# A change to a kernel

A Trainium2 kernel in Tile for eight cores. Each change is traced through the code before it is run; then its result is given, and at the end why.

## The inputs

From the reference program:

~~~python
kernel_name = 'mk_sandwich_d1_jaxref_r4_da796e'
~~~

The reference program's inputs, by name, type and shape, before any split over the cores:

~~~text
L0_attn_x: bfloat16 [8, 512, 512]
L0_attn_w_attn: bfloat16 [512, 1536]
L0_attn_b_attn: bfloat16 [1536]
L0_attn_w_proj: bfloat16 [512, 512]
L0_attn_b_proj: bfloat16 [512]
L0_ffn_w_fc: bfloat16 [2048, 512]
L0_ffn_w_proj: bfloat16 [512, 2048]
~~~

## The kernel

This version passes the check below.

~~~python
from contextlib import ExitStack
from concourse import mybir, bass
from concourse.libnrt import PhysicalAddress, get_dma_mask_from_physical, logical_to_physical_core_id
BF = mybir.dt.bfloat16
F32 = mybir.dt.float32
I32 = mybir.dt.int32
ACT = mybir.ActivationFunctionType
ALU = mybir.AluOpType
AX = mybir.AxisListType
ET = mybir.EngineType
T, E, H, HD, F = 512, 512, 16, 32, 2048
NT = T // 128
NE = E // 128
BUSY = (ET.PE, ET.Activation, ET.DVE, ET.Pool)
GROUPS = [list(range(8))]
ROOT_E = 22.625
V_SCALE = ROOT_E / E ** 0.5
def input_shard_spec():
    a = ("core_a", "core_b", "hbm")
    return {
        "L0_attn_x": (a, None, None),
        "L0_ffn_w_fc": (a, None),
        "L0_ffn_w_proj": (None, a),
    }
def kernel(tc, ins, outs):
    nc = tc.nc
    out = outs[0]
    V, S, G, PE = nc.vector, nc.scalar, nc.gpsimd, nc.tensor
    with ExitStack() as es:
        sb = es.enter_context(tc.sbuf_pool(name="sb", bufs=1))
        wk = es.enter_context(tc.sbuf_pool(name="wk", bufs=3))
        ps = es.enter_context(tc.psum_pool(name="ps", bufs=1))
        xin = ins["L0_attn_x"][0].rearrange("(i p) e -> p i e", p=128)
        wa = ins["L0_attn_w_attn"].rearrange("(c p) (w e) -> p c w e", p=128, w=3)
        x = [sb.tile([128, E], BF, name=f"x{i}") for i in range(NT)]
        wqk = [sb.tile([128, NE, 2, 256], BF, name=f"wqk{k}") for k in range(2)]
        wfc = sb.tile([128, 2, E], BF, name="wfc")
        wpj = sb.tile([128, NE, 256], BF, name="wpj")
        wv = sb.tile([128, NE, E], BF, name="wv")
        wo = sb.tile([128, NE, E], BF, name="wo")
        nc.sync.dma_start(out=x[0][:], in_=xin[:, 0, :])
        nc.scalar.dma_start(out=x[1][:], in_=xin[:, 1, :])
        nc.sync.dma_start(out=wqk[0][:, :, 0, :], in_=wa[:, :, 0, 0:256])
        nc.scalar.dma_start(out=wqk[0][:, :, 1, :], in_=wa[:, :, 1, 0:256])
        nc.sync.dma_start(out=wfc[:], in_=ins["L0_ffn_w_fc"].rearrange("(q p) d -> p q d", p=128))
        nc.sync.dma_start(out=wpj[:], in_=ins["L0_ffn_w_proj"].rearrange("(c p) h -> p c h", p=128))
        nc.sync.dma_start(out=wv[:], in_=wa[:, :, 2, :])
        nc.sync.dma_start(out=x[2][:], in_=xin[:, 2, :])
        nc.sync.dma_start(out=x[3][:], in_=xin[:, 3, :])
        nc.sync.dma_start(out=wqk[1][:, :, 0, :], in_=wa[:, :, 0, 256:512])
        nc.sync.dma_start(out=wqk[1][:, :, 1, :], in_=wa[:, :, 1, 256:512])
        nc.sync.dma_start(out=wo[:], in_=ins["L0_attn_w_proj"].rearrange("(c p) e -> p c e", p=128))
        ba = ins["L0_attn_b_attn"]
        bv = sb.tile([128, E], BF, name="bv")
        bqk_r = sb.tile([8, 128], BF, name="bqk_r")
        bo = sb.tile([1, E], BF, name="bo")
        es.enter_context(tc.manual_schedule(engines={ET.PE, ET.Activation, ET.DVE, ET.Pool}))
        wsrc = sb.tile([128, 512], BF, name="wsrc")
        V.memset(wsrc[:], 0.0)
        ident = sb.tile([128, 128], BF, name="ident")
        G.memset(ident[:], 0.0)
        G.affine_select(ident[:], ident[:], [[-1, 128]], ALU.not_equal, 1.0, base=0, channel_multiplier=1)
        nhalf = sb.tile([128, 8], F32, name="nhalf")
        G.memset(nhalf[:], -0.5)
        G.dma_start(out=bqk_r[:], in_=ba[0:1024].rearrange("(g p) -> g p", p=128))
        ones_f = sb.tile([128, 128], F32, name="ones_f")
        ones_b = sb.tile([128, 128], BF, name="ones_b")
        vaug = sb.tile([128, NT, H, HD + 1], BF, name="vaug")
        hT = [sb.tile([128, 16, 128], BF, name=f"hT{j}") for j in range(NT)]
        warm = ps.tile([128, 512], F32, name="warm", tag="mm", bufs=2)
        for _ in range(10):
            PE.matmul(warm[:], lhsT=wsrc[:, 0:128], rhs=wsrc[:], start=True, stop=True)
        def rsqrt(dst, src):
            G.tensor_tensor(dst, src, nhalf[:, 0:src.shape[-1]], ALU.pow)
        def transpose4(src4):
            t = ps.tile([128, 4, 128], BF, name="tp", tag="av", bufs=2)
            for c in range(4):
                PE.transpose(t[:, c, :], src4(c), ident[:])
            return t
        xnT = sb.tile([128, NE, T], BF, name="xnT")
        mv = sb.tile([128, NT, 2], F32, name="mv1")
        ve = sb.tile([128, NT], F32, name="ve1")
        r1 = [sb.tile([128, 1], F32, name=f"r1_{k}") for k in range(NT)]
        sums = sb.tile([128, 2], F32, name="sums")
        junk = sb.tile([128, 1024], BF, name="junk")
        xn = {}
        def ln_stats(i):
            st = wk.tile([128, 6], F32, name="st")
            V.bn_stats(st[:], x[i][:])
            V.bn_aggr(mv[:, i, :], st[:])
            V.tensor_scalar(ve[:, i:i + 1], mv[:, i, 1:2], 1e-5, None, ALU.add)
            rsqrt(r1[i][:], ve[:, i:i + 1])
        def ln_stats_act(i):
            S.activation(junk[:, 0:E], x[i][:], ACT.Copy, accum_out=sums[:, 0:1])
            S.activation(junk[:, 0:E], x[i][:], ACT.Square, accum_out=sums[:, 1:2])
        def ln_stats_act2(i):
            V.tensor_scalar(mv[:, i, 0:1], sums[:, 0:1], 1.0 / E, None, ALU.mult)
            m2 = wk.tile([128, 1], F32, name="m2")
            V.scalar_tensor_tensor(m2[:], mv[:, i, 0:1], 1.0, mv[:, i, 0:1], ALU.mult, ALU.mult)
            V.tensor_scalar(mv[:, i, 1:2], sums[:, 1:2], 1.0 / E, 1e-5, ALU.mult, ALU.add)
            V.tensor_tensor(ve[:, i:i + 1], mv[:, i, 1:2], m2[:], ALU.subtract)
            rsqrt(r1[i][:], ve[:, i:i + 1])
        def ln_apply(i):
            xn[i] = wk.tile([128, E], BF, name="xn", bufs=4)
            V.tensor_scalar(xn[i][:], x[i][:], mv[:, i, 0:1], r1[i][:], ALU.subtract, ALU.mult)
        def x_T(i, copy):
            t = transpose4(lambda c: xn[i][:, c * 128:(c + 1) * 128])
            copy(xnT[:, :, i * 128:(i + 1) * 128], t[:])
        def v_proj(i):
            p = ps.tile([128, E], F32, name="mm", tag="mm", bufs=2)
            for c in range(NE):
                PE.matmul(p[:], lhsT=xnT[:, c, i * 128:(i + 1) * 128], rhs=wv[:, c, :], start=c == 0, stop=c == NE - 1)
            V.scalar_tensor_tensor(vaug[:, i, :, 0:HD], p[:].rearrange("p (h d) -> p h d", d=HD), V_SCALE,
                                   bv[:].rearrange("p (h d) -> p h d", d=HD), ALU.mult, ALU.add)
        asum = sb.tile([128, 2], F32, name="asum")
        every_s = sb.tile([128, 8, 2], F32, name="every_s")
        bqk = sb.tile([128, 4, 2], F32, name="bqk")
        w1r = sb.tile([128, NE, 256], BF, name="w1r")
        w2r = sb.tile([128, 2, E], BF, name="w2r")
        ln_stats_act(1)
        ln_stats(0)
        ln_stats_act2(1)
        ln_apply(0)
        ln_apply(1)
        G.dma_start(out=bv[:], in_=ba[1024:1536].partition_broadcast(128))
        G.dma_start(out=bo[:], in_=ins["L0_attn_b_proj"][:].rearrange("(o e) -> o e", o=1))
        G.memset(vaug[:, :, :, HD:HD + 1], ROOT_E)
        G.memset(ones_f[:], 1.0)
        G.memset(ones_b[:], 1.0)
        x_T(0, S.copy)
        x_T(1, S.copy)
        tb = ps.tile([128, 8], BF, name="tb", tag="mm", bufs=2)
        PE.transpose(tb[:], bqk_r[:], ident[0:8, 0:8])
        V.tensor_copy(bqk[:], tb[:].rearrange("p (w g) -> p g w", w=2))
        S.activation(junk[:], wfc[:].rearrange("p c o -> p (c o)"), ACT.Abs, accum_out=asum[:, 0:1])
        S.activation(junk[:], wpj[:].rearrange("p c o -> p (c o)"), ACT.Abs, accum_out=asum[:, 1:2])
        with tc.collective(replica_groups=GROUPS, shared_outs=[every_s[:]], sems=1) as cc:
            cc.remote_dma_broadcast_einops(every_s[:], asum[:], remote_sem=cc.sems[0], repeat="R p f -> S p R f")
            cc.wait_inc(cc.sems[0], 16, acquire=[every_s[:]])
        qk = [sb.tile([128, 4, 2, 256], BF, name=f"qk{k}") for k in range(2)]
        O = [sb.tile([128, 2, E], BF, name=f"O{j}") for j in range(2)]
        ri_all = sb.tile([128, 16, 2, 2], F32, name="ri_all")
        def qk_proj(half, g):
            p = ps.tile([128, 2, 256], F32, name="mm", tag="mm", bufs=2)
            for which in range(2):
                w = wqk[g // 2][:, :, which, (g % 2) * 128:(g % 2 + 1) * 128]
                for c in range(NE):
                    PE.matmul(p[:, which, :], lhsT=w[:, c, :], rhs=xnT[:, c, half * 256:half * 256 + 256], start=c == 0, stop=c == NE - 1)
            V.tensor_tensor(qk[half][:, g], p[:], bqk[:, g, :].unsqueeze(2).to_broadcast([128, 2, 256]), ALU.add)
        class Unit:
            def __init__(self, g, pr, half):
                self.g, self.pr, self.half = g, pr, half
                self.q0 = half * 256
                tiles = [(i, max(self.q0, i * 128)) for i in range(2 * half + 2)]
                self.chunks = [tiles] if half == 0 else [tiles[0:2], tiles[2:4]]
                self.pt = {}
            def scores(self, n):
                g, pr, q0 = self.g, self.pr, self.q0
                ch = self.chunks[n]
                sc = ps.tile([128, 2, 512], F32, name="sc", tag="sc", bufs=2)
                p = wk.tile([128, 2, 512], BF, name="pt", bufs=6)
                off = 0
                for i, t0 in ch:
                    w = q0 + 256 - t0
                    for hh in range(2):
                        a = 32 * (2 * pr + hh)
                        PE.matmul(sc[:, hh, off:off + w], lhsT=qk[i // 2][a:a + 32, g, 1, (i % 2) * 128:(i % 2 + 1) * 128],
                                  rhs=qk[self.half][a:a + 32, g, 0, t0 - q0:256], start=True, stop=True, tile_position=(a, 0))
                    self.pt[i] = (p, off, t0)
                    off += w
                S.activation(p[:, :, 0:off], sc[:, :, 0:off], ACT.Exp)
                for i, t0 in ch:
                    if i * 128 >= q0:
                        o = self.pt[i][1]
                        G.affine_select(p[:, :, o:o + 128], p[:, :, o:o + 128], [[0, 2], [1, 128]], ALU.is_ge, 0.0, base=0, channel_multiplier=-1)
            def values(self):
                g, pr, half = self.g, self.pr, self.half
                bank = ps.tile([128, 512], F32, name="av", tag="av", bufs=2)
                av = bank[:, 0:4 * HD + 4].rearrange("p (j h d) -> p j h d", j=2, h=2)
                for _ in range(2):
                    PE.matmul(bank[:, 256:512], lhsT=wsrc[:, 0:128], rhs=wsrc[:, 0:256], start=True, stop=True)
                for jj in range(2):
                    j = 2 * half + jj
                    for hh in range(2):
                        for i in range(j + 1):
                            p, o, t0 = self.pt[i]
                            o += j * 128 - t0
                            PE.matmul(av[:, jj, hh, :], lhsT=p[:, hh, o:o + 128], rhs=vaug[:, i, 4 * g + 2 * pr + hh, :], start=i == 0, stop=i == j)
                ri = ri_all[:, half * 8 + 2 * g + pr]
                V.reciprocal(ri, av[:, :, :, HD])
                c0 = 128 * g + 64 * pr
                V.tensor_tensor(O[half][:, :, c0:c0 + 64].rearrange("p j (h d) -> p j h d", d=HD), av[:, :, :, 0:HD],
                                ri.unsqueeze(3).to_broadcast([128, 2, 2, HD]), ALU.mult)
        cnt = sb.tile([128, 1], F32, name="cnt")
        flag = sb.tile([1, 1], I32, name="flag")
        def count_safe():
            lo = wk.tile([128, 64], F32, name="lo", bufs=1)
            f = ri_all[:].rearrange("p u j h -> p (u j h)")
            V.tensor_scalar(lo[:], f, 2.0 ** -60, None, ALU.is_gt)
            V.scalar_tensor_tensor(lo[:], f, 2.0 ** 60, lo[:], ALU.is_lt, ALU.mult, accum_out=cnt[:])
        def set_flag():
            n = ps.tile([1, 1], F32, name="n", tag="av", bufs=2)
            PE.matmul(n[:], lhsT=cnt[:], rhs=ones_f[:, 0:1], start=True, stop=True)
            V.tensor_scalar(flag[:], n[:], 64.0 * 128 + 0.5, None, ALU.is_lt)
        def attention_true_max():
            for h in range(H):
                g, a = h // 4, 32 * (h % 4)
                for j in range(NT):
                    w = (j + 1) * 128
                    sc = ps.tile([128, 2, 512], F32, name="sc", tag="sc", bufs=2)
                    for i in range(j + 1):
                        PE.matmul(sc[:, 0, i * 128:(i + 1) * 128], lhsT=qk[j // 2][a:a + 32, g, 0, (j % 2) * 128:(j % 2 + 1) * 128],
                                  rhs=qk[i // 2][a:a + 32, g, 1, (i % 2) * 128:(i % 2 + 1) * 128], start=True, stop=True, tile_position=(a, 0))
                    s = wk.tile([128, E], F32, name="zz", bufs=2)
                    V.tensor_copy(s[:, 0:w], sc[:, 0, 0:w])
                    G.affine_select(s[:, w - 128:w], s[:, w - 128:w], [[-1, 128]], ALU.is_ge, -3e38, base=0, channel_multiplier=1)
                    nm = wk.tile([128, 1], F32, name="nmu")
                    V.tensor_reduce(nm[:], s[:, 0:w], axis=AX.X, op=ALU.max)
                    V.tensor_scalar(nm[:], nm[:], -1.0, None, ALU.mult)
                    p = wk.tile([128, 2, 512], BF, name="pt", bufs=6)
                    S.activation(p[:, 0, 0:w], s[:, 0:w], ACT.Exp, bias=nm[:])
                    t = ps.tile([128, 4, 128], BF, name="tp", tag="av", bufs=2)
                    for i in range(j + 1):
                        PE.transpose(t[:, i, :], p[:, 0, i * 128:(i + 1) * 128], ident[:])
                    V.tensor_copy(p[:, 1, 0:w], t[:].rearrange("p i t -> p (i t)")[:, 0:w])
                    av = ps.tile([128, HD + 1], F32, name="av1", tag="av", bufs=2)
                    for i in range(j + 1):
                        PE.matmul(av[:], lhsT=p[:, 1, i * 128:(i + 1) * 128], rhs=vaug[:, i, h, :], start=i == 0, stop=i == j)
                    ri = wk.tile([128, 1], F32, name="mu2")
                    V.reciprocal(ri[:], av[:, HD:HD + 1])
                    V.tensor_scalar(O[j // 2][:, j % 2, h * HD:(h + 1) * HD], av[:, 0:HD], ri[:], None, ALU.mult)
        gam = sb.tile([128, 2], F32, name="gam")
        thr = sb.tile([128, 2], F32, name="thr")
        nthr = sb.tile([128, 2], F32, name="nthr")
        w1m = sb.tile([128, 1024], BF, name="w1m")
        w2m = sb.tile([128, 1024], BF, name="w2m")
        csm = sb.tile([128, 4], F32, name="csm")
        w1T = sb.tile([128, 8, 1024], BF, name="w1T")
        w2T = sb.tile([128, 8, 1024], BF, name="w2T")
        cs8 = sb.tile([128, 8, 4], F32, name="cs8")
        csb = sb.tile([128, E], F32, name="csb")
        def w_transposes(n):
            if n < 2:
                t = transpose4(lambda c: wfc[:, n, c * 128:(c + 1) * 128])
                V.tensor_copy(w1r[:, :, n * 128:(n + 1) * 128], t[:])
            else:
                q = n - 2
                t = transpose4(lambda c: wpj[:, c, q * 128:(q + 1) * 128])
                V.tensor_copy(w2r[:, q, :].rearrange("p (c o) -> p c o", o=128), t[:])
        def gammas():
            tot = sb.tile([128, 2], F32, name="tot")
            V.tensor_reduce(tot[:], every_s[:].rearrange("p r f -> p f r"), axis=AX.X, op=ALU.add)
            pg = ps.tile([128, 2], F32, name="pg", tag="av", bufs=2)
            PE.matmul(pg[:], lhsT=ones_f[:], rhs=tot[:], start=True, stop=True)
            V.tensor_scalar(gam[:], pg[:], 1.0 / (F * E), None, ALU.mult)
            V.tensor_scalar(thr[:], gam[:], 1e-6, 0.5, ALU.add, ALU.mult)
            V.tensor_scalar(nthr[:], thr[:], -1.0, None, ALU.mult)
        def ternary(k, src, dst):
            f = src[:].rearrange("p c o -> p (c o)")
            lt = wk.tile([128, 1024], BF, name="lt", bufs=1)
            V.tensor_scalar(lt[:], f, nthr[:, k:k + 1], None, ALU.is_lt)
            V.scalar_tensor_tensor(dst[:], f, thr[:, k:k + 1], lt[:], ALU.is_gt, ALU.subtract)
        def my_colsum():
            pc = ps.tile([128, 4], F32, name="pc", tag="av", bufs=2)
            for c in range(4):
                for q in range(2):
                    PE.matmul(pc[:, c:c + 1], lhsT=w2m[:, q * 512 + c * 128:q * 512 + c * 128 + 128], rhs=ones_b[:, 0:1], start=q == 0, stop=q == 1)
            V.tensor_copy(csm[:], pc[:])
        def colsum():
            cs = sb.tile([128, 4], F32, name="cs")
            V.tensor_reduce(cs[:], cs8[:].rearrange("p r c -> p c r"), axis=AX.X, op=ALU.add)
            dg = sb.tile([128, 4, 128], F32, name="dg")
            pcs = ps.tile([128, E], F32, name="pcs", tag="mm", bufs=2)
            for c in range(4):
                V.tensor_scalar(dg[:, c, :], ident[:], cs[:, c:c + 1], None, ALU.mult)
                PE.matmul(pcs[:, c * 128:(c + 1) * 128], lhsT=ones_f[:], rhs=dg[:, c, :], start=True, stop=True)
            V.tensor_copy(csb[:], pcs[:])
        x1 = [sb.tile([128, E], F32, name=f"x1_{j}") for j in range(NT)]
        mr = [sb.tile([128, 1], F32, name=f"mr{j}") for j in range(NT)]
        x2 = [sb.tile([128, E], BF, name=f"x2_{j}") for j in range(NT)]
        x2T = [sb.tile([128, NE, 128], BF, name=f"x2T{j}") for j in range(NT)]
        def stats(src):
            st = wk.tile([128, 6], F32, name="st")
            V.bn_stats(st[:], src)
            m = wk.tile([128, 2], F32, name="m")
            V.bn_aggr(m[:], st[:])
            return m
        def bridge(j, tag="mm"):
            t = transpose4(lambda c: O[j // 2][:, j % 2, c * 128:(c + 1) * 128])
            oT = wk.tile([128, NE, 128], BF, name="oT")
            V.tensor_copy(oT[:], t[:])
            yield
            p = ps.tile([128, E], F32, name="mm", tag=tag, bufs=2)
            for c in range(NE):
                PE.matmul(p[:], lhsT=oT[:, c, :], rhs=wo[:, c, :], start=c == 0, stop=False)
            PE.matmul(p[:], lhsT=ones_b[0:1, :], rhs=bo[:], start=False, stop=True)
            m = stats(p[:])
            v = wk.tile([128, 1], F32, name="v")
            V.tensor_scalar(v[:], m[:, 1:2], 1e-5, None, ALU.add)
            r = wk.tile([128, 1], F32, name="r")
            rsqrt(r[:], v[:])
            yield
            V.scalar_tensor_tensor(x1[j][:], p[:], r[:], x[j][:], ALU.mult, ALU.add)
            V.tensor_tensor(mr[j][:], m[:, 0:1], r[:], ALU.mult)
            m = stats(x1[j][:])
            v = wk.tile([128, 1], F32, name="v")
            V.tensor_scalar(v[:], m[:, 1:2], 1.0 + 1e-6, 1e-11, ALU.mult, ALU.add)
            r = wk.tile([128, 1], F32, name="r")
            rsqrt(r[:], v[:])
            yield
            V.tensor_scalar(x2[j][:], x1[j][:], m[:, 0:1], r[:], ALU.subtract, ALU.mult)
            yield
            t = transpose4(lambda c: x2[j][:, c * 128:(c + 1) * 128])
            V.tensor_copy(x2T[j][:], t[:])
            yield
        w1v = w1T[:].rearrange("p r (c q o) -> p r c q o", c=NE, q=2)
        w2v = w2T[:].rearrange("p r (q o) -> p r q o", q=2)
        res = [sb.tile([128, E], BF, name=f"res{j}") for j in range(NT)]
        h2 = {}
        def ffn1(j, half):
            if half == 0 and j not in h2:
                h2[j] = wk.tile([128, 16, 128], BF, name="h2", bufs=2)
            sc = ps.tile([128, 2, 512], F32, name="sc", tag="sc", bufs=2)
            for kk in range(8):
                k = half * 8 + kk
                for c in range(NE):
                    PE.matmul(sc[:, kk // 4, (kk % 4) * 128:(kk % 4 + 1) * 128], lhsT=w1v[:, k // 2, c, k % 2, :], rhs=x2T[j][:, c, :],
                              start=c == 0, stop=c == NE - 1)
            S.activation(hT[j][:, half * 8:half * 8 + 8, :], sc[:].rearrange("p b (k t) -> p (b k) t", t=128), ACT.Gelu, scale=gam[:, 0:1])
        def squares(j):
            for half in range(2):
                h = hT[j][:, half * 8:half * 8 + 8, :]
                V.tensor_tensor(h2[j][:, half * 8:half * 8 + 8, :], h, h, ALU.mult)
        acc = {}
        def sums(j):
            gr = ps.tile([128, 2], F32, name="gr", tag="av", bufs=2)
            for n, src in ((0, hT[j]), (1, h2[j])):
                for k in range(16):
                    PE.matmul(gr[:, n:n + 1], lhsT=src[:, k, :], rhs=ones_b[:, 0:1], start=k == 0, stop=k == 15)
            acc[j, 0] = gr
        def product(j):
            if (j, 1) not in acc:
                acc[j, 1] = ps.tile([128, E], F32, name="mm", tag="mm", bufs=2)
            for k in range(16):
                PE.matmul(acc[j, 1][:], lhsT=hT[j][:, k, :], rhs=w2v[:, k // 2, k % 2, :], start=k == 0, stop=k == 15)
        def finish(j):
            gr, p = acc[j, 0], acc[j, 1]
            nmu = wk.tile([128, 1], F32, name="nmu")
            V.tensor_scalar(nmu[:], gr[:, 0:1], -1.0 / F, None, ALU.mult)
            mu2 = wk.tile([128, 1], F32, name="mu2")
            V.tensor_scalar(mu2[:], nmu[:], nmu[:], -1e-6, ALU.mult, ALU.add)
            v = wk.tile([128, 1], F32, name="v")
            V.scalar_tensor_tensor(v[:], gr[:, 1:2], 1.0 / F, mu2[:], ALU.mult, ALU.subtract)
            r = wk.tile([128, 1], F32, name="r")
            rsqrt(r[:], v[:])
            z = wk.tile([128, E], F32, name="z", bufs=2)
            V.scalar_tensor_tensor(z[:], csb[:], nmu[:], p[:], ALU.mult, ALU.add)
            m = stats(z[:])
            cj = wk.tile([128, 1], F32, name="cj")
            V.tensor_scalar(cj[:], r[:], gam[:, 1:2], None, ALU.mult)
            c2 = wk.tile([128, 1], F32, name="c2")
            V.tensor_tensor(c2[:], cj[:], cj[:], ALU.mult)
            v2 = wk.tile([128, 1], F32, name="v2")
            V.tensor_scalar(v2[:], m[:, 1:2], c2[:], 1e-5, ALU.mult, ALU.add)
            r2 = wk.tile([128, 1], F32, name="r2")
            rsqrt(r2[:], v2[:])
            g = wk.tile([128, 1], F32, name="g")
            V.tensor_tensor(g[:], r2[:], cj[:], ALU.mult)
            nk = wk.tile([128, 1], F32, name="nk")
            V.scalar_tensor_tensor(nk[:], m[:, 0:1], g[:], mr[j][:], ALU.mult, ALU.add)
            zz = wk.tile([128, E], F32, name="zz", bufs=2)
            V.tensor_scalar(zz[:], z[:], g[:], nk[:], ALU.mult, ALU.subtract)
            V.tensor_tensor(res[j][:], zz[:], x1[j][:], ALU.add)
        units = {(g, pr, h): Unit(g, pr, h) for g in range(4) for pr in range(2) for h in range(2)}
        A = lambda g, pr: units[g, pr, 0]
        B = lambda g, pr: units[g, pr, 1]
        br = [bridge(j) for j in range(NT)]
        step = lambda j: next(br[j])
        qk_proj(0, 0)
        qk_proj(0, 1)
        A(0, 0).scores(0)
        A(0, 1).scores(0)
        ln_stats(2)
        ln_stats(3)
        V.tensor_scalar(bv[:], bv[:], V_SCALE, None, ALU.mult)
        v_proj(0)
        A(1, 0).scores(0)
        v_proj(1)
        A(1, 1).scores(0)
        A(0, 0).values()
        qk_proj(0, 2)
        A(0, 1).values()
        w_transposes(0)
        w_transposes(1)
        qk_proj(0, 3)
        A(2, 0).scores(0)
        A(1, 0).values()
        A(2, 1).scores(0)
        w_transposes(2)
        w_transposes(3)
        ln_apply(2)
        ln_apply(3)
        A(1, 1).values()
        A(3, 0).scores(0)
        x_T(2, S.copy)
        gammas()
        x_T(3, S.copy)
        A(3, 1).scores(0)
        A(2, 0).values()
        ternary(0, w1r, w1m)
        qk_proj(1, 0)
        A(2, 1).values()
        v_proj(2)
        B(0, 0).scores(0)
        A(3, 0).values()
        with tc.collective(replica_groups=GROUPS, shared_outs=[w1T[:], w2T[:], cs8[:]], sems=3) as cc:
            cc.remote_dma_broadcast_einops(w1T[:], w1m[:], remote_sem=cc.sems[0], repeat="R p f -> S p R f")
            ternary(1, w2r, w2m)
            B(0, 0).scores(1)
            A(3, 1).values()
            v_proj(3)
            B(0, 1).scores(0)
            step(0)
            qk_proj(1, 1)
            B(0, 1).scores(1)
            my_colsum()
            cc.remote_dma_broadcast_einops(w2T[:], w2m[:], remote_sem=cc.sems[1], repeat="R p f -> S p R f")
            cc.remote_dma_broadcast_einops(cs8[:], csm[:], remote_sem=cc.sems[2], repeat="R p f -> S p R f")
            cc.wait_inc(cc.sems[0], 16, acquire=[w1T[:]])
            cc.wait_inc(cc.sems[1], 16, acquire=[w2T[:]])
            cc.wait_inc(cc.sems[2], 16, acquire=[cs8[:]])
        B(0, 0).values()
        step(0)
        B(1, 0).scores(0)
        step(1)
        B(1, 0).scores(1)
        B(0, 1).values()
        qk_proj(1, 2)
        B(1, 1).scores(0)
        step(0)
        B(1, 1).scores(1)
        step(1)
        B(1, 0).values()
        step(0)
        B(2, 0).scores(0)
        qk_proj(1, 3)
        B(2, 0).scores(1)
        B(1, 1).values()
        step(1)
        B(2, 1).scores(0)
        step(0)
        B(2, 1).scores(1)
        B(2, 0).values()
        step(1)
        B(3, 0).scores(0)
        B(3, 0).scores(1)
        B(2, 1).values()
        step(1)
        B(3, 1).scores(0)
        B(3, 1).scores(1)
        B(3, 0).values()
        ffn1(0, 0)
        B(3, 1).values()
        count_safe()
        step(2)
        step(3)
        ffn1(0, 1)
        step(2)
        step(3)
        ffn1(1, 0)
        set_flag()
        step(2)
        step(3)
        ffn1(1, 1)
        step(2)
        step(3)
        product(0)
        unsafe = nc.values_load(flag[0:1, 0:1], min_val=0, max_val=1, engines=BUSY)
        with tc.If(unsafe != 0, preferred_fallthrough_block=True):
            attention_true_max()
            for j in range(NT):
                for _ in bridge(j, "sc"):
                    pass
            for j in range(2):
                ffn1(j, 0)
                ffn1(j, 1)
            product(0)
        step(2)
        step(3)
        squares(0)
        sums(0)
        squares(1)
        colsum()
        every = [sb.tile([128, 8, E], BF, name=f"every{j}") for j in range(NT)]
        ov = out.rearrange("b (j p) e -> p b j e", p=128)
        with tc.collective(replica_groups=GROUPS, shared_outs=[e[:] for e in every], sems=NT) as cc:
            def send(j):
                for arm in tc.SwitchCoreId([ET.Pool, ET.SP]):
                    rank = arm.logical % 8
                    chip = arm.logical - rank
                    phys = [logical_to_physical_core_id(chip + k, arm.node_id_4, trn_type="TRN2") for k in range(8)]
                    masks = [get_dma_mask_from_physical(phys[k], phys[0]) for k in range(8)]
                    if rank:
                        pa = PhysicalAddress.from_phys(phys[0], node_id=arm.node_id_4)
                        cc.remote_dma(every[j][:, rank, :], res[j][:], remote_sem=cc.sems[j], pid=pa.pnc, routing_id=pa.rid, dma_engine_mask=masks[rank])
                    else:
                        if j == 0:
                            cc.wait_entry_barrier(synchronizes=[every[k][:] for k in range(NT)])
                        nc.sync.dma_start(out=ov[:, 0, j, :], in_=res[j][:])
                        cc.wait_inc(cc.sems[j], sum(bin(m).count("1") for m in masks[1:]), acquire=[every[j][:]])
                        nc.sync.dma_start(out=ov[:, 1:8, j, :], in_=every[j][:, 1:8, :])
            finish(0)
            send(0)
            ffn1(2, 0)
            ffn1(2, 1)
            product(1)
            sums(1)
            squares(2)
            finish(1)
            send(1)
            ffn1(3, 0)
            ffn1(3, 1)
            product(2)
            sums(2)
            squares(3)
            finish(2)
            send(2)
            sums(3)
            product(3)
            finish(3)
            send(3)
~~~

## The check

Each version is built for the chip and then run in the instruction-level simulator with its race detector on. The run must end, and the outputs must be finite and agree with the reference within bounds. A version can fail by a data race, a semaphore race, a deadlock, NaN or inf, wrong values, a read of memory that it has not written, or a refusal by the build. The simulator fills memory that was never written with NaN and refuses most reads of bytes that still belong to an earlier tile. Tile gives a tile its slot at its first write; tiles of one tag take their slots in the order in which the code first writes them, while other ready work may be reordered; a deadlock over slots is found when the kernel is built.

## Change 1, to the kernel above

~~~diff
--- before.py
+++ after.py
@@ -278,6 +278,7 @@
         x1 = [sb.tile([128, E], F32, name=f"x1_{j}") for j in range(NT)]
         mr = [sb.tile([128, 1], F32, name=f"mr{j}") for j in range(NT)]
         x2 = [sb.tile([128, E], BF, name=f"x2_{j}") for j in range(NT)]
+        oT = [sb.tile([128, NE, 128], BF, name=f"oT{j}") for j in range(NT)]
         x2T = [sb.tile([128, NE, 128], BF, name=f"x2T{j}") for j in range(NT)]
         def stats(src):
             st = wk.tile([128, 6], F32, name="st")
@@ -287,12 +288,11 @@
             return m
         def bridge(j, tag="mm"):
             t = transpose4(lambda c: O[j // 2][:, j % 2, c * 128:(c + 1) * 128])
-            oT = wk.tile([128, NE, 128], BF, name="oT")
-            V.tensor_copy(oT[:], t[:])
+            V.tensor_copy(oT[j][:], t[:])
             yield
             p = ps.tile([128, E], F32, name="mm", tag=tag, bufs=2)
             for c in range(NE):
-                PE.matmul(p[:], lhsT=oT[:, c, :], rhs=wo[:, c, :], start=c == 0, stop=False)
+                PE.matmul(p[:], lhsT=oT[j][:, c, :], rhs=wo[:, c, :], start=c == 0, stop=False)
             PE.matmul(p[:], lhsT=ones_b[0:1, :], rhs=bo[:], start=False, stop=True)
             m = stats(p[:])
             v = wk.tile([128, 1], F32, name="v")
@@ -374,7 +374,7 @@
         units = {(g, pr, h): Unit(g, pr, h) for g in range(4) for pr in range(2) for h in range(2)}
         A = lambda g, pr: units[g, pr, 0]
         B = lambda g, pr: units[g, pr, 1]
-        br = [bridge(j) for j in range(NT)]
+        br = [bridge(j, "mm" if j < 2 else "sc") for j in range(NT)]
         step = lambda j: next(br[j])
         qk_proj(0, 0)
         qk_proj(0, 1)
@@ -465,32 +465,36 @@
         step(2)
         step(3)
         ffn1(0, 1)
-        step(2)
-        step(3)
+        set_flag()
         ffn1(1, 0)
-        set_flag()
-        step(2)
-        step(3)
+        unsafe = nc.values_load(flag[0:1, 0:1], min_val=0, max_val=1, engines=BUSY)
+        squares(0)
         ffn1(1, 1)
-        step(2)
-        step(3)
         product(0)
-        unsafe = nc.values_load(flag[0:1, 0:1], min_val=0, max_val=1, engines=BUSY)
         with tc.If(unsafe != 0, preferred_fallthrough_block=True):
             attention_true_max()
             for j in range(NT):
                 for _ in bridge(j, "sc"):
-                    pass
+                    if j > 1:
+                        break
             for j in range(2):
                 ffn1(j, 0)
                 ffn1(j, 1)
+            squares(0)
             product(0)
         step(2)
         step(3)
-        squares(0)
+        squares(1)
+        product(1)
+        step(2)
+        step(3)
         sums(0)
-        squares(1)
         colsum()
+        step(2)
+        step(3)
+        sums(1)
+        step(2)
+        step(3)
         every = [sb.tile([128, 8, E], BF, name=f"every{j}") for j in range(NT)]
         ov = out.rearrange("b (j p) e -> p b j e", p=128)
         with tc.collective(replica_groups=GROUPS, shared_outs=[e[:] for e in every], sems=NT) as cc:
@@ -513,13 +517,11 @@
             send(0)
             ffn1(2, 0)
             ffn1(2, 1)
-            product(1)
-            sums(1)
-            squares(2)
             finish(1)
             send(1)
             ffn1(3, 0)
             ffn1(3, 1)
+            squares(2)
             product(2)
             sums(2)
             squares(3)
~~~

### Trace

1. The hunks in order.
 - `oT` moves from a `wk` tile (3 slots of 1024 bytes) to four `sb` tiles `oT0..oT3`; `bridge` writes and reads `oT[j]`.
 - `br` gives bridges 2 and 3 the tag `sc` instead of `mm` for `p`.
 - Before the If, the later steps of bridges 2 and 3 go; `set_flag`, the `values_load` and `squares(0)` move up.
 - In the If, bridges 2 and 3 break at their first yield, and `squares(0)` is added.
 - After the If, the order is steps 2/3, `squares(1)`, `product(1)`, steps, `sums(0)`, `colsum()`, steps, `sums(1)`, steps.
 - In the collective, `product(1)` and `sums(1)` go, and `squares(2)` moves after `send(1)` and `ffn1(3, ·)`.

2. `oT` ownership. The write is `V.tensor_copy(oT[j][:], t[:])`, in the first segment of each bridge. For j=2 and 3 it runs after `count_safe()`, reading `O[1]`, which `B(3, 1).values()` has completed in the code. The reader `lhsT=oT[j][:, c, :]` is in the second segment, now after the If. On the unsafe arm, `attention_true_max()` rewrites `O`, and `bridge(j, "sc")` rewrites `oT[2]` and `oT[3]` before its break. The second segment therefore sees the right bytes on both arms. The new name is defined before the generators first run.

3. Space. Persistent `sb` tiles add up as follows: up to `ones_b` 28960; `vaug` 4224, `hT` 16384, `xnT` 4096 make 53664; statistics, `junk`, `bqk`, `w1r`, `w2r` reach 59984; `qk`, `O`, `ri_all` and small tiles 72560; `w1m` to `cs8` 109568; `csb`, `dg`, `x1`, `x2`, `x2T` about 130088; `oT` 134184; `res` 138280; `every` 171048. The `wk` side is about 35400: `pt` 12288, `h2` 8192, `xn`, `z`, `zz` 4096 each, `lt` 2048 and small ones. The total is near 206450 bytes of about 208 KiB usable (the Trainium skill's SBUF page), and the diff's growth is only 1024 bytes. Small-tile padding is not in that sum, but nothing here points to an overflow.

4. Tag `sc`. Is a two-bank slot free for `p` of bridges 2 and 3? Before the If the last `sc` tile is that of `ffn1(1, 1)`, read by its Gelu. After the If the second segments take two `sc` slots, and the third segments read `p` in `x1[j] = p*r + x[j]`, after which both slots can be released. The next `sc` tile is in `ffn1(2, 0)`, later in the code. This tag has no cycle.

5. Flag and squares. `set_flag()` reads `cnt` from `count_safe()`, which is earlier, and `values_load` follows the write of `flag`. `squares(0)` reads both halves of `hT[0]`: `ffn1(0, 0)` and `ffn1(0, 1)` precede it. On the unsafe arm it is repeated after `ffn1(0, ·)` is. `squares(1)` runs after the If, so it reads the final `hT[1]`. `h2` has two slots: `squares(2)` needs the slot of `h2[0]`, whose last read is in `sums(0)`, well before. These close.

6. Tag `mm`, `bufs=2`. The first writes from the end of the attention onward are these. `product(0)` writes `acc[0, 1]`, in `mm`. On the If arm the same tile is written again, since `(j, 1)` is already in `acc`. Bridges 2 and 3 no longer use `mm`. After the If, `product(1)` does `acc[j, 1] = ps.tile([128, E], F32, name="mm", tag="mm", bufs=2)` and writes it. Then `colsum()` does `pcs = ps.tile([128, E], F32, name="pcs", tag="mm", bufs=2)`.
 The question is who holds the two slots when `pcs` has its first matmul. `acc[0, 1]` has its last reader in `finish(0)`: `V.scalar_tensor_tensor(z[:], csb[:], nmu[:], p[:], ...)`. `acc[1, 1]` has its last reader in the same line of `finish(1)`. Both come after `colsum()` in the code, so both slots are occupied.

7. Can either release come without `pcs`? The reader in `finish(0)` also reads `csb`. Its only writer is `V.tensor_copy(csb[:], pcs[:])` in `colsum()`. So `pcs` waits for a slot; the slot waits for the read of `p` in `finish(0)`; that read waits for `csb`; and `csb` waits for `pcs`. `finish(1)` needs `csb` in the same way, so the second slot closes the same cycle. Reordering does not help: these are data dependencies, and tiles of one tag are first written in code order, so `pcs` cannot overtake `acc[1, 1]`. Before the diff, `product(1)` stood after `finish(0)` and `send(0)`; at `colsum()` only `acc[0, 1]` was live, leaving one slot.

8. Tag `av`, `bufs=2`. `sums(0)` writes `gr` for j=0, and `sums(1)` now writes a second `gr` before `finish(0)`. Both are held until their `finish`. The fifth segments of bridges 2 and 3 then call `transpose4`, which takes an `av` tile. The fourth segment took none. With `manual_schedule` on PE and DVE, the copy `V.tensor_copy(x2T[j][:], t[:])` precedes `finish(0)` in the code, and `finish(0)` is what would release the first `gr`. If those engines keep code order, this is a second cycle. It does not matter to the first, which stands on data dependencies and on the order of first writes in tag `mm`.

9. Remaining places. In the collective, `finish(1)` reads `gr` and `acc` of j=1, written earlier in the code, and `ffn1(2, 0)` needs `x2T[2]` from the fifth segment. The send semaphores and their counts are untouched. `product(2)` and `sums(2)` follow `finish(1)`, so they add no further demand beyond what is released.

10. Weighing. The `mm` cycle among `acc[0, 1]`, `acc[1, 1]`, `pcs` and `csb` exists on every schedule and on both arms of the If, and slots are allotted when the kernel is built. The `av` cycle is of the same kind. No race or stale read is met before it. The forecast is a slot deadlock found at the build.

Verdict before the run: it deadlocks (chance of passing: 3 in 100).

### Result

The version deadlocked.

~~~text
concourse.bass_interp.DeadlockException: Deadlock detected!
Tile pcs_3057 (needed by I-3059, InstMatmult from kernel.py::276) is waiting for a slot of tag 'mm' of pool 'ps' (bufs=2); all of that tag's slots are held by mm_1128, mm_2984.
If the tiles on a line above must be live at the same time, raise bufs= for their tag or give some of them another tag.
Core 0, ins I-3061, InstMatmult from kernel.py::276 deadlocked waiting for instruction I-3059, InstMatmult from kernel.py::276 to start in instruction I-3061
Core 0, ins I-3063, InstMatmult from kernel.py::276 deadlocked waiting for instruction I-3061, InstMatmult from kernel.py::276 to start in instruction I-3063
Core 0, ins I-3066, InstTensorCopy from kernel.py::277 deadlocked waiting for instruction I-3059, InstMatmult from kernel.py::276 to complete in instruction I-3066
Core 0, ins I-3066, InstTensorCopy from kernel.py::277 deadlocked waiting for instruction I-3061, InstMatmult from kernel.py::276 to complete in instruction I-3066
Core 0, ins I-3066, InstTensorCopy from kernel.py::277 deadlocked waiting for instruction I-3065, InstMatmult 
~~~

## Trying a fix

Steps 6 and 7 found it: `pcs_3057` waits for tag 'mm', while `mm_1128` is `acc[0, 1]` and `mm_2984` is `acc[1, 1]`. While `pcs` stays in tag 'mm' with `bufs=2`, one cure is to put `colsum()` before `product(1)`. Step 8's `av` cycle is mended too: `sums(1)` is moved behind the last transposes.

~~~diff
--- before.py
+++ after.py
@@ -486,14 +486,14 @@
         step(3)
         squares(1)
+        colsum()
         product(1)
         step(2)
         step(3)
         sums(0)
-        colsum()
+        step(2)
+        step(3)
         step(2)
         step(3)
         sums(1)
-        step(2)
-        step(3)
         every = [sb.tile([128, 8, E], BF, name=f"every{j}") for j in range(NT)]
         ov = out.rearrange("b (j p) e -> p b j e", p=128)
~~~

At `colsum()` only `acc[0, 1]` holds an `mm` slot, and the copy to `csb` frees the other for `product(1)`. The last transposes find one `av` slot beside the `gr` of `sums(0)`; their copies free it for `sums(1)`. Both products and both `gr` tiles then live until their `finish`, with no new `mm` or `av` tile between. The remaining risk is the SBUF total, 1024 bytes larger, and the earlier flag load. Chance of passing: 88 in 100.

The patched version passed the check.

The run confirms a cure of the fault for the check, but not on a chip, where the patched version was not run. No run tested either of the two moves alone. It gives up `product(1)` ahead of `colsum()` and `sums(1)` ahead of the last transposes.

## Why change 1 failed

The rule: tag `mm` has `bufs=2`, tiles of one tag take slots in code order, and a slot is freed only after its tile's last use, here the read in `finish`.

The same `colsum()` lines stood in the first passing kernel. There `product(1)` came after `finish(0)`, so only `acc[0, 1]` was held at `colsum()`. The last `transpose4` calls came before `sums(0)`, so no `gr` held an `av` slot when they ran, and `sums(1)` came after `finish(0)`.

On a chip. The build stops while the instructions are being ordered, so no program exists and nothing reaches a chip.

The trace in hindsight. The forecast was right. Steps 6 and 7 decided it: two `mm` slots, two accumulators held until `finish`, and `csb` reachable only through `pcs`.

Step 3's byte sums recount: 28960, 59984, 109568 and 171048 all hold, and growth is 4096 - 3072 = 1024 bytes.

Step 8's second cycle was stated conditionally and was not run by itself; the message names only `mm` as a tag with no free slot. If DVE keeps code order it holds: `gr` of j=0 and of j=1 fill `av`, and `V.tensor_copy(x2T[j][:], t[:])` stands before `finish(0)`. The patched version does not have it, because `sums(1)` now follows the fifth segments of bridges 2 and 3. Its pass leaves open whether the engines would have closed that cycle.

To carry over. When a change moves the first write of a tile earlier, list every tile of its tag still waiting for its last reader, and check whether that reader needs a value whose producer must take a slot of the same tag.
